# A change to a kernel

A Trainium2 kernel in raw Bass. Each change is traced through the code before it is run; then its result is given, and at the end why.

## The inputs

From the reference program:

~~~python
kernel_name = 'mk_gnn_resnorm_d4_gnn_r8_1c951b'
~~~

The reference program's inputs, by name, type and shape:

~~~text
x: float32 [12500, 32]
src: int32 [400000]
dst: int32 [400000]
edge_attr_3: float32 [400000, 3]
edge_weight: float32 [400000]
L0_gnn_W: float32 [32, 32]
L0_gnn_b: float32 [32]
L1_gnn_w: float32 [4, 32, 32]
L1_gnn_fc_w: float32 [1, 64]
L1_gnn_fc_b: float32 [1]
L1_gnn_bias: float32 [32]
L3_gnn_w1: float32 [1, 64]
L3_gnn_b1: float32 [64]
L3_gnn_w2: float32 [64, 384]
L3_gnn_b2: float32 [384]
~~~

## The kernel

This version passes the check below. Parts that the changes do not touch are left out, as marked.

~~~python
from contextlib import ExitStack, contextmanager
from math import pi, sqrt
import concourse.bass as bass
from concourse import mybir
F32 = mybir.dt.float32
I32 = mybir.dt.int32
U16 = mybir.dt.uint16
BF16 = mybir.dt.bfloat16
ALU = mybir.AluOpType
ACT = mybir.ActivationFunctionType
AX = mybir.AxisListType
P = 128
NODES = 12500
EDGES = 400000
F = 32
# ... lines 16 to 18 left out
BINS = -(-NODES // P)
# ... lines 20 to 23 left out
SLOTS = 4
# ... lines 25 to 35 left out
MUL = 8
# ... lines 37 to 42 left out
    def sem(name):
        made.append(nc.alloc_semaphore(name))
        return made[-1]
    k.sem = sem
# ... lines 47 to 52 left out
class Steps:
    def __init__(self, engine, semaphore):
        self.engine, self.semaphore, self.n = engine, semaphore, 0
    def restart(self):
        self.engine.sem_clear(self.semaphore)
        self.n = 0
    def step(self, instruction):
        instruction.then_inc(self.semaphore, 1)
        self.n += 1
        return self.n
    def wait(self, n=None):
        self.engine.wait_ge(self.semaphore, self.n if n is None else n)
def spread(ap, axis, n):
    ap = ap.unsqueeze(axis)
    shape = list(ap.shape)
    shape[axis] = n
    return ap.broadcast_to(shape)
def turn(i, slot, of):
    return i * (SLOTS // of) + slot // of + 1
# ... lines 72 to 74 left out
def setup(nc, k):
    with stage(nc, k) as ctx:
# ... lines 77 to 82 left out
        def _(pool):
# ... lines 84 to 88 left out
            pool.memset(k.before[:], 1.0).then_inc(cleared, 1)
# ... lines 90 to 98 left out
        def _(dve):
            dve.memset(k.x[:, BINS - 1, :], 0.0).then_inc(padded, 1)
            dve.wait_ge(made, 6)
            dve.tensor_scalar(k.half_less[:], k.iota[:], -1.0, 0.5, ALU.mult, ALU.add).then_inc(padded, 1)
# ... lines 103 to 122 left out
def pack_edges(nc, k, q):
    CHUNKS = 5
    CHUNK = COLS // CHUNKS
    with stage(nc, k) as ctx:
# ... lines 127 to 191 left out
        def _(dve):
# ... lines 193 to 214 left out
            for c in range(CHUNKS):
# ... lines 216 to 221 left out
                dve.tensor_reduce(norm[:, 0, :], square, AX.X, ALU.add).then_inc(squares_summed, 1)
# ... lines 223 to 239 left out
def sort_memory(nc, ctx, name):
# ... lines 241 to 245 left out
    q.count, q.total, q.start, q.first = (sb(n, [P, BINS]) for n in ("count", "total", "start", "first"))
# ... lines 247 to 249 left out
    q.bin_of, q.start_of, q.node_of = (sb(n, [P, TCOLS]) for n in ("bin_of", "start_of", "node_of"))
    q.entry = sb("entry_made", [P, TCOLS, 2], I32)
# ... lines 252 to 257 left out
def count_bins(act, k, q, steps):
    with act.Fori(0, BINS + 1) as b:
        act.sem_clear(steps)
        act.activation(q.mine[:].bitcast(BF16), q.bins[:], ACT.Sign, bias=k.half_less[:, bass.ds(b, 1)],
                       accum_out=q.signs[:, bass.ds(b, 1)]).then_inc(steps, 1)
        act.wait_ge(steps, 1)
def find_counts(dve, s, q):
    s.step(dve.tensor_scalar(q.signs[:], q.signs[:], float(COLS), 0.5, ALU.add, ALU.mult))
    s.wait()
    s.step(dve.tensor_tensor(q.count[:], q.signs[:, 0:BINS], q.signs[:, 1:BINS + 1], ALU.subtract))
    s.wait()
def sum_counts(pe, k, q, sums, summed):
    pe.matmul(sums[:, 0, 0:BINS], k.ones[:], q.count[:], start=True, stop=True)
    pe.matmul(sums[:, 1, 0:BINS], k.before[:], q.count[:], start=True, stop=True).then_inc(summed, 1)
def make_table(dve, s, k, q, sums):
# ... lines 273 to 275 left out
    s.step(dve.tensor_tensor_scan(q.start[:], one, q.total[:], 0.0, ALU.mult, ALU.add))
    s.wait()
    s.step(dve.tensor_tensor(q.start[:], q.start[:], q.total[:], ALU.subtract))
    s.wait()
    s.step(dve.scalar_tensor_tensor(q.first[:], q.start[:], -1.0, sums[:, 1, 0:BINS], ALU.add, ALU.add))
# ... lines 281 to 287 left out
    s.step(dve.tensor_tensor_scan(q.last_group[:], one, q.groups[:], 0.0, ALU.mult, ALU.add))
    s.wait()
    s.step(dve.tensor_tensor(q.shift[:], q.last_group[:], q.groups[:], ALU.subtract))
    s.wait()
    s.step(dve.scalar_tensor_tensor(q.shift[:], q.shift[:], -float(GROUP), q.start[:], ALU.mult, ALU.add))
    s.wait()
    s.step(dve.tensor_tensor(q.groups[:, 0:BINS - 1], q.shift[:, 1:BINS], q.shift[:, 0:BINS - 1],
                             ALU.subtract))
    s.step(dve.tensor_tensor(q.passed[:], spread(q.last_group[:, 0:BINS - 1], 1, TCOLS),
                             spread(k.group_no[:], 2, BINS - 1), ALU.is_le))
    s.wait()
    s.step(dve.tensor_tensor(q.shifted[:], q.passed[:], spread(q.groups[:, 0:BINS - 1], 1, TCOLS), ALU.mult))
    s.step(dve.tensor_reduce(q.bin_of[:], q.passed[:], AX.X, ALU.add))
    s.wait()
    s.step(dve.tensor_reduce(q.start_of[:], q.shifted[:], AX.X, ALU.add))
    s.wait()
    s.step(dve.scalar_tensor_tensor(q.start_of[:], k.group_no[:], float(GROUP), q.start_of[:],
                                    ALU.mult, ALU.add))
    s.wait()
    s.step(dve.tensor_scalar(q.entry[:, :, 0], q.start_of[:], float(EDGES), None, ALU.min))
    s.step(dve.tensor_copy(q.entry[:, :, 1], q.bin_of[:]))
    s.step(dve.tensor_scalar(q.node_of[:], q.bin_of[:], float(P), None, ALU.mult))
    s.wait()
def move_table(queue, k, q, name, made, stored, loaded):
    queue.wait_ge(made, 1)
    queue.dma_start(k.entry_dram[:, :].rearrange("(p c) e -> p c e", p=P), q.entry[:]).then_inc(stored, 16)
    queue.dma_start(k.node_dram[:].rearrange("(p c) -> p c", p=P), q.node_of[:]).then_inc(stored, 16)
    queue.wait_ge(stored, 32)
    queue.dma_start(k.entry[name][0:1, :, :], k.entry_dram.unsqueeze(0)).then_inc(loaded, 16)
    queue.dma_start(k.first_node[name][:], k.node_dram.partition_broadcast(P)).then_inc(loaded, 16)
    queue.wait_ge(loaded, 32)
def place_bin(dve, s, k, q, b):
    s.restart()
    s.step(dve.tensor_scalar(q.mine[:], q.bins[:], k.iota[:, bass.ds(b, 1)], None, ALU.is_equal))
    s.wait()
    s.step(dve.tensor_tensor_scan(q.running[:], k.ones[:, 0:1].broadcast_to([P, COLS]), q.mine[:],
                                  q.first[:, bass.ds(b, 1)], ALU.mult, ALU.add))
# ... lines 325 to 343 left out
RUN = 25
HALF = [13, 12]
AT = [0, 13]
# ... lines 347 to 354 left out
def stage_rows(sp, k, m, rows):
    def fetch(i, s):
        at = i * RUN + AT[s]
        sp.dma_start(m.index[s][:], k.place_i[:, bass.ds(at, HALF[s])]).then_inc(m.staged[s], 16)
        sp.dma_start(m.row[s][:], rows[:, bass.ds(at, HALF[s]), :]).then_inc(m.staged[s], 16)
# ... lines 360 to 365 left out
def write_rows(pool, m, table):
    with pool.Fori(0, ROUNDS):
        for s in range(2):
            pool.wait_ge(m.staged[s], 32)
            pool.sem_clear(m.staged[s])
# ... lines 371 to 376 left out
def order_by_dst(nc, k, q):
    with stage(nc, k) as ctx:
# ... lines 379 to 381 left out
        own, places_ready, copied = k.sem("dst_place_steps"), k.sem("dst_places_ready"), k.sem("dst_rows_copied")
        block = ctx.enter_context(nc.Block())
        def in_order(engine):
            return engine.value_load(k.in_order[0:1, 0:1], min_val=0, max_val=1) == 1
        @block.sync
        def _(sp):
            with sp.If(in_order(sp)):
                sp.dma_start(k.edges_by_dst[0:EDGES, :].rearrange("(p t) w -> p t w", p=P),
                             k.rows[:]).then_inc(copied, 16)
                sp.wait_ge(copied, 16)
# ... lines 392 to 395 left out
        def _(pool):
            with pool.If(in_order(pool)):
                pool.nop()
# ... lines 399 to 401 left out
        def _(dve):
            s = Steps(dve, own)
            with dve.If(in_order(dve)):
                dve.nop()
# ... lines 406 to 424 left out
def sum_messages(nc, k, table, q=None):
    first = q is not None
    width = F + 1 if first else F
    name = "weighted" if first else f"hop_{k.hops}"
    k.hops += 1
    with stage(nc, k) as ctx:
        def sb(n, shape, dt):
            return [ctx.enter_context(nc.sbuf_tensor(f"{name}_{n}{s}", shape, dt)) for s in range(SLOTS)]
        def sem(n):
            return [k.sem(f"{name}_{n}{s}") for s in range(SLOTS)]
# ... lines 435 to 438 left out
        message = sb("message", [P, PER, width], F32) if first else far
        weight = sb("weight", [P, PER], F32) if first else None
# ... lines 441 to 444 left out
        far_free = sem("far_free")
        message_ready = sem("message_ready")
        message_free = sem("message_free")
        part_ready = sem("part_ready")
        part_free = sem("part_free")
        weight_saved = sem("weight_saved") if first else None
        if first:
# ... lines 452 to 457 left out
        added = k.sem(f"{name}_added")
        cleared = k.sem(f"{name}_cleared")
        block = ctx.enter_context(nc.Block())
        entry, first_node = k.entry["by_dst"], k.first_node["by_dst"]
        @block.sync
        def _(sp):
            if first:
                sp.dma_start(k.place_i[:], k.in_src.rearrange("(p t) -> p t", p=P)).then_inc(src_loaded, 16)
            def load(i, s):
                at = sp.value_load(entry[0:1, bass.ds(i * SLOTS + s, 1), 0], min_val=0, max_val=EDGES)
                sp.dma_start(rows[s][:], k.edges_by_dst[bass.ds(at, GROUP), :].rearrange(
                    "(p j) w -> p j w", p=P)).then_inc(rows_in[s], 16)
            def retire(i, s):
                sp.wait_ge(rows_free[s], 1)
                sp.sem_clear(rows_free[s])
                if first:
                    sp.dma_start(k.weight_by_group[bass.ds(i * SLOTS + s, 1), :].rearrange(
# ... lines 475 to 483 left out
            if first:
# ... lines 485 to 487 left out
        def _(pool):
            for s in range(SLOTS):
                pool.sem_inc(far_free[s], 1)
            with pool.Fori(0, TURNS):
                for s in range(SLOTS):
                    pool.wait_ge(rows_in[s], 16)
                    pool.sem_clear(rows_in[s])
                    pool.wait_ge(far_free[s], 1)
                    pool.sem_clear(far_free[s])
# ... lines 497 to 502 left out
        def _(dve):
            own_steps = Steps(dve, own)
            dve.memset(k.sums[:], 0.0).then_inc(cleared, 1)
            if first:
# ... lines 507 to 511 left out
            if first:
# ... lines 513 to 520 left out
            def select(i, s, again=True):
# ... lines 522 to 524 left out
                own_steps.step(dve.tensor_scalar(local[s][:], rows[s][:, :, 1],
                                                 first_node[:, bass.ds(i * SLOTS + s, 1)], None,
                                                 ALU.subtract))
                if first:
                    own_steps.step(dve.tensor_tensor(message[s][:, :, 0:F], far[s][:],
                                                     spread(rows[s][:, :, 2], 2, F), ALU.mult))
# ... lines 531 to 534 left out
                own_steps.step(dve.tensor_tensor(hot[s][:], spread(k.iota[:], 1, PER),
                                                 spread(local[s][:], 2, P), ALU.is_equal))
                own_steps.wait()
                dve.sem_inc(message_ready[s], 1)
                dve.sem_inc(rows_free[s], 1)
                if first:
                    dve.sem_inc(far_free[s], 1)
            def accumulate(i, s):
                at = dve.value_load(entry[0:1, bass.ds(i * SLOTS + s, 1), 1], min_val=0, max_val=BINS - 1)
                dve.wait_ge(part_ready[s], i + 1)
                if s:
                    dve.wait_ge(added, s)
                sums = k.sums[:, bass.ds(at * (F + 1), width)]
                dve.tensor_tensor(sums, sums, part[s][:, 0:width], ALU.add).then_inc(added, 1)
                dve.wait_ge(added, s + 1)
                dve.sem_inc(part_free[s], 1)
            def one_turn(i, again=True):
                dve.sem_clear(added)
                for s in range(SLOTS):
                    select(i, s, again)
                    if s:
                        accumulate(i, s - 1)
                accumulate(i, SLOTS - 1)
            if not first:
# ... lines 559 to 580 left out
        def _(pe):
            def one_turn(i):
                for s in range(SLOTS):
                    pe.wait_ge(message_ready[s], i + 1)
                    if not first:
# ... lines 586 to 590 left out
                    last.then_inc(part_ready[s], 1)
                    pe.wait_ge(part_ready[s], i + 1)
                    pe.sem_inc(message_free[s], 1)
                    if not first:
                        pe.sem_inc(far_free[s], 1)
            if not first:
# ... lines 597 to 606 left out
        def _(act):
            if not first:
# ... lines 609 to 613 left out
def project(nc, k, name, source, depth, weights, width, finish):
    with stage(nc, k) as ctx:
        def sem(n):
            return k.sem(f"{name}_{n}")
# ... lines 618 to 621 left out
        rows_staged, rows_turned, copied, multiplied = sem("rows_staged"), sem("rows_turned"), sem("copied"), sem("multiplied")
# ... lines 623 to 636 left out
        def _(pe):
            with pe.Fori(0, BINS // BATCH) as i:
# ... lines 639 to 642 left out
                pe.wait_ge(copied, i + 1)
# ... lines 644 to 648 left out
        def _(act):
            with act.Fori(0, BINS // BATCH) as i:
                act.wait_ge(rows_turned, i + 1)
                act.copy(turned[:].rearrange("f b p -> f (b p)"),
                         turned_ps[0:depth, 0:BATCH * P]).then_inc(copied, 1)
def normalize(nc, k, name, before=None, after=None, store=()):
    with stage(nc, k) as ctx:
# ... lines 656 to 666 left out
        def _(dve):
            s = Steps(dve, own)
            if before:
                before(dve, s)
            s.step(dve.tensor_reduce(mean[:], k.x[:], AX.X, ALU.add))
            s.wait()
            s.step(dve.tensor_scalar(mean[:], mean[:], 1.0 / F, None, ALU.mult))
            s.wait()
            s.step(dve.tensor_tensor(centred[:], k.x[:], spread(mean[:], 2, F), ALU.subtract))
            s.wait()
            s.step(dve.tensor_tensor(square[:], centred[:], centred[:], ALU.mult))
            s.wait()
            dve.tensor_reduce(spread_of[:], square[:], AX.X, ALU.add).then_inc(variance_ready, 1)
# ... lines 680 to 682 left out
            s.step(dve.tensor_tensor(k.x[:], centred[:], spread(spread_of[:], 2, F), ALU.mult))
# ... lines 684 to 701 left out
def first_update(nc, k):
    sums = k.sums[:].rearrange("p (b w) -> p b w", w=F + 1)
    def source(dve, s, i, staged):
        s.step(dve.tensor_copy(staged[:], sums[:, bass.ds(i * BATCH, BATCH), 0:F]))
    def finish(dve, s, i, out):
        x = k.x[:, bass.ds(i * BATCH, BATCH), :]
        s.step(dve.tensor_tensor(k.update[:], out, spread(k.b0[:], 1, BATCH), ALU.add))
# ... lines 709 to 713 left out
    def after(dve, s):
        s.step(dve.tensor_copy(k.degree[:], sums[:, :, F]))
        s.step(dve.tensor_copy(k.far_rows[:, :, 0:F], k.x[:]))
        for half in range(2):
            s.step(dve.tensor_tensor(k.scorer_parts[:], k.w1_by_f[:],
                                     spread(k.fc[:, half * F:(half + 1) * F], 1, HEADS), ALU.mult))
            s.wait()
            s.step(dve.tensor_reduce(k.scorer[:, half * HEADS:(half + 1) * HEADS], k.scorer_parts[:],
                                     AX.X, ALU.add))
# ... lines 723 to 725 left out
    def scores_source(dve, s, i, staged):
        s.step(dve.tensor_copy(staged[:], k.x[:, bass.ds(i * BATCH, BATCH), :]))
    def scores_finish(dve, s, i, out):
        s.step(dve.tensor_scalar(k.own_score[:, bass.ds(i * BATCH, BATCH), :], out[:, :, 0:HEADS],
                                 k.fcb[:], None, ALU.add))
        s.step(dve.tensor_copy(k.far_rows[:, bass.ds(i * BATCH, BATCH), F + 1:F + 1 + HEADS],
# ... lines 732 to 742 left out
def bound_scores(nc, k):
    with stage(nc, k) as ctx:
# ... lines 745 to 754 left out
        def _(dve):
            s = Steps(dve, own)
            a_dst = k.far_rows[:, :, F + 1:F + 1 + HEADS].rearrange("p b h -> p h b")
            s.step(dve.tensor_reduce(extremes[:, 0:HEADS], a_dst, AX.X, ALU.max))
            s.step(dve.tensor_reduce(extremes[:, HEADS:], a_dst, AX.X, ALU.min))
            s.wait()
            s.step(dve.tensor_scalar(extremes[:, HEADS:], extremes[:, HEADS:], -1.0, None, ALU.mult))
# ... lines 762 to 764 left out
            s.step(dve.tensor_reduce(extreme[:], turned[0:2 * HEADS, 0:P], AX.X, ALU.max))
# ... lines 766 to 771 left out
            s.step(dve.tensor_tensor(reach[:], k.own_score[:], spread(extremes[:, 0:HEADS], 1, BINS), ALU.add))
            s.wait()
            s.step(dve.tensor_reduce(width[:, HEADS:], width[:, 0:HEADS], AX.X, ALU.max))
            terms = k.node_terms[:].rearrange("p (b t) -> p b t", t=2 * HEADS)
            s.step(dve.tensor_copy(terms[:, :, 0:HEADS], k.own_score[:]))
            s.step(dve.scalar_tensor_tensor(terms[:, :, HEADS:], reach[:], 0.2, reach[:], ALU.mult, ALU.max))
# ... lines 778 to 787 left out
def attend(nc, k):
    W = F + 1
    with stage(nc, k) as ctx:
        def sb(n, shape, dt, count):
            return [ctx.enter_context(nc.sbuf_tensor(f"att_{n}{s}", shape, dt)) for s in range(count)]
        def sem(n, count):
            return [k.sem(f"att_{n}{s}") for s in range(count)]
# ... lines 795 to 813 left out
        gathered, far_free = sem("gathered", SLOTS), sem("far_free", SLOTS)
        hot_ready, absent_ready = sem("hot_ready", 2), sem("absent_ready", 2)
# ... lines 816 to 821 left out
        message_ready, part_ready, part_free = sem("message_ready", 2), sem("part_ready", 2), sem("part_free", 2)
# ... lines 823 to 838 left out
        entry, first_node = k.entry["by_src"], k.first_node["by_src"]
        def load_rows(sp):
            for s in range(SLOTS):
                sp.sem_inc(rows_free[s], 1)
            with sp.Fori(0, TURNS) as i:
                for s in range(SLOTS):
                    at = sp.value_load(entry[0:1, bass.ds(i * SLOTS + s, 1), 0], min_val=0, max_val=EDGES)
                    sp.wait_ge(rows_free[s], 1)
                    sp.sem_clear(rows_free[s])
                    sp.dma_start(rows[s][:], k.edges_by_src[bass.ds(at, GROUP), :].rearrange(
                        "(p j) w -> p j w", p=P)).then_inc(rows_in[s], 16)
        def gather_far(pool):
            for s in range(SLOTS):
                pool.sem_inc(far_free[s], 1)
            with pool.Fori(0, TURNS):
                for s in range(SLOTS):
                    pool.wait_ge(rows_in[s], 16)
                    pool.sem_clear(rows_in[s])
                    pool.wait_ge(far_free[s], 1)
                    pool.sem_clear(far_free[s])
# ... lines 859 to 863 left out
        def general_vector(dve):
# ... lines 865 to 870 left out
            def select(i, s):
# ... lines 872 to 874 left out
                own_steps.step(dve.tensor_scalar(local[c][:], rows[s][:, :, 1],
                                                 first_node[:, bass.ds(i * SLOTS + s, 1)], None,
                                                 ALU.subtract))
                own_steps.wait()
                own_steps.step(dve.tensor_tensor(hot[c][:], spread(k.iota[:], 1, PER),
                                                 spread(local[c][:], 2, P), ALU.is_equal))
                own_steps.wait()
                dve.sem_inc(hot_ready[c], 1)
                dve.sem_inc(rows_free[s], 1)
            def mask(i, s):
                c = s % 2
                dve.wait_ge(absent_ready[c], turn(i, s, 2))
                dve.tensor_tensor(masked[c][:], spread(absent[c][:], 2, HEADS),
                                  spread(far[s][:, :, W:W + HEADS], 3, P), ALU.add).then_inc(masked_ready[c], 1)
            def raise_maximum(i, s, at):
                c = s % 2
                own_steps.restart()
                own_score = k.own_score[:].rearrange("p b h -> p (b h)")[:, bass.ds(at * HEADS, HEADS)]
                maximum = k.maximum[:, bass.ds(at * HEADS, HEADS)]
                dve.wait_ge(masked_turned[c], turn(i, s, 2))
                own_steps.step(dve.tensor_reduce(top[c][:, 0, :], masked_ps[:], AX.X, ALU.max))
# ... lines 896 to 900 left out
                own_steps.step(dve.scalar_tensor_tensor(top[c][:, 2, :], top[c][:, 1, :], 0.2, top[c][:, 1, :],
                                                        ALU.mult, ALU.max))
# ... lines 903 to 906 left out
                own_steps.step(dve.tensor_tensor(top[c][:, 3, :], maximum, node_terms[c][:, HEADS:2 * HEADS],
                                                 ALU.subtract))
# ... lines 909 to 912 left out
            def edge_scores(i, s):
                c = s % 2
                own_steps.restart()
                dve.wait_ge(terms_spread[c], turn(i, s, 2))
# ... lines 917 to 919 left out
                own_steps.step(dve.scalar_tensor_tensor(score[c][:, 1], score[c][:, 0], 0.2, score[c][:, 0],
                                                        ALU.mult, ALU.max))
                own_steps.wait()
                own_steps.step(dve.tensor_tensor(score[c][:, 0], score[c][:, 1],
                                                 terms_ps[:, :, HEADS:2 * HEADS], ALU.subtract))
# ... lines 925 to 929 left out
            def messages(i, s):
                c = s % 2
                own_steps.restart()
                dve.wait_ge(share_ready[c], turn(i, s, 2))
                own_steps.step(dve.tensor_tensor(
                    message[c][:].rearrange("p j (h w) -> p j h w", h=HEADS),
                    spread(far[s][:, :, 0:W], 2, HEADS), spread(share[c][:], 3, W), ALU.mult))
                own_steps.wait()
                dve.sem_inc(message_ready[c], 1)
                dve.sem_inc(far_free[s], 1)
            def accumulate(i, s, at):
                c = s % 2
                own_steps.restart()
                sums = k.attention[:, bass.ds(at * (HEADS * W), HEADS * W)]
                own_steps.step(dve.tensor_tensor(scaled[:], sums.rearrange("p (h w) -> p h w", h=HEADS),
                                                 spread(rescale[c][:], 2, W), ALU.mult))
                dve.wait_ge(part_ready[c], turn(i, s, 2))
                own_steps.wait()
                own_steps.step(dve.tensor_tensor(sums, scaled[:].rearrange("p h w -> p (h w)"),
                                                 part[c][:, 0:HEADS * W], ALU.add))
                own_steps.wait()
                dve.sem_inc(part_free[c], 1)
            with dve.Fori(0, TURNS) as i:
                for s in range(0, SLOTS, 2):
                    at = [dve.value_load(entry[0:1, bass.ds(i * SLOTS + s + d, 1), 1],
                                         min_val=0, max_val=BINS - 1) for d in range(2)]
# ... lines 956 to 959 left out
                    raise_maximum(i, s, at[0])
                    raise_maximum(i, s + 1, at[1])
# ... lines 962 to 965 left out
                    accumulate(i, s, at[0])
                    accumulate(i, s + 1, at[1])
        def general_tensor(pe):
# ... lines 969 to 971 left out
            def turn_hot(i, s):
                c = s % 2
                pe.wait_ge(hot_ready[c], turn(i, s, 2))
                if s:
                    pe.wait_ge(hot_copied[(s - 1) % 2], turn(i, s - 1, 2))
# ... lines 977 to 979 left out
            def turn_masked(i, s):
                c = s % 2
                pe.wait_ge(masked_ready[c], turn(i, s, 2))
# ... lines 983 to 988 left out
            def spread_terms(i, s):
                c = s % 2
                pe.wait_ge(terms_ready[c], turn(i, s, 2))
                pe.wait_ge(hot_copied[c], turn(i, s, 2))
# ... lines 993 to 997 left out
            def sum_nodes(i, s):
                c = s % 2
                pe.wait_ge(message_ready[c], turn(i, s, 2))
                pe.wait_ge(part_free[c], turn(i, s, 2))
# ... lines 1002 to 1004 left out
                last.then_inc(part_ready[c], 1)
# ... lines 1006 to 1015 left out
        def general_scalar(act):
            def hide(i, s):
                c = s % 2
                act.wait_ge(hot_ready[c], turn(i, s, 2))
                act.activation(absent[c][:], hot[c][:], ACT.Copy, bias=-BIG, scale=BIG).then_inc(absent_ready[c], 1)
            def copy_hot(i, s):
                c = s % 2
                act.wait_ge(hot_in_psum[c], turn(i, s, 2))
                act.copy(hot_turned[c][:], hot_ps[:]).then_inc(hot_copied[c], 1)
            def exponents(i, s):
                c = s % 2
                act.wait_ge(terms_ready[c], turn(i, s, 2))
                act.activation(rescale[c][:], top[c][:, 3, :], ACT.Exp)
                act.wait_ge(score_ready[c], turn(i, s, 2))
# ... lines 1030 to 1038 left out
        def bounded_vector(dve):
# ... lines 1040 to 1044 left out
            def select(i, s):
                own_steps.restart()
                dve.wait_ge(gathered[s], (i + 1) * (16 * PER))
                own_steps.step(dve.tensor_scalar(b_local[s][:], rows[s][:, :, 1],
                                                 first_node[:, bass.ds(i * SLOTS + s, 1)], None,
                                                 ALU.subtract))
                own_steps.wait()
                own_steps.step(dve.tensor_tensor(b_hot[s][:], spread(k.iota[:], 1, PER),
                                                 spread(b_local[s][:], 2, P), ALU.is_equal))
# ... lines 1054 to 1056 left out
            def edge_scores(i, s):
# ... lines 1058 to 1062 left out
                own_steps.step(dve.scalar_tensor_tensor(b_score[s][:, 1], b_score[s][:, 0], 0.2,
                                                        b_score[s][:, 0], ALU.mult, ALU.max))
                own_steps.wait()
                own_steps.step(dve.tensor_tensor(b_score[s][:, 0], b_score[s][:, 1],
                                                 b_terms[s % 2][:, :, HEADS:2 * HEADS], ALU.subtract))
# ... lines 1068 to 1072 left out
            def messages(i, s):
                own_steps.restart()
                dve.wait_ge(b_share_ready[s], i + 1)
                own_steps.step(dve.tensor_tensor(
                    b_message[s][:].rearrange("p j (h w) -> p j h w", h=HEADS),
                    spread(far[s][:, :, 0:W], 2, HEADS), spread(b_share[s][:], 3, W), ALU.mult))
                own_steps.wait()
                dve.sem_inc(b_message_ready[s], 1)
                dve.sem_inc(far_free[s], 1)
            def accumulate(i, s):
                at = dve.value_load(entry[0:1, bass.ds(i * SLOTS + s, 1), 1], min_val=0, max_val=BINS - 1)
                dve.wait_ge(b_part_ready[s], i + 1)
                if s:
                    dve.wait_ge(b_added, s)
                sums = k.attention[:, bass.ds(at * (HEADS * W), HEADS * W)]
                dve.tensor_tensor(sums, sums, part[s % 2][:, 0:HEADS * W], ALU.add).then_inc(b_added, 1)
                dve.wait_ge(b_added, s + 1)
                dve.sem_inc(part_free[s % 2], 1)
            with dve.Fori(0, TURNS) as i:
                dve.sem_clear(b_added)
                for s in range(SLOTS + 1):
                    if s < SLOTS:
                        select(i, s)
                    if s >= 1:
                        edge_scores(i, s - 1)
                        if s >= 2:
                            accumulate(i, s - 2)
                        messages(i, s - 1)
                accumulate(i, SLOTS - 1)
        def bounded_tensor(pe):
# ... lines 1103 to 1107 left out
            def spread_terms(i, s):
                at = pe.value_load(entry[0:1, bass.ds(i * SLOTS + s, 1), 1], min_val=0, max_val=BINS - 1)
                pe.wait_ge(b_hot_copied[s], i + 1)
                pe.wait_ge(b_terms_read[s], i + 1)
                for j in range(PER):
                    last = pe.matmul(b_terms[s % 2][:, j, 0:2 * HEADS], b_turned[s][:, j * P:(j + 1) * P],
                                     k.node_terms[:, bass.ds(at * 8, 8)], start=True, stop=True)
                last.then_inc(b_terms_spread[s], 1)
            def sum_nodes(i, s):
                pe.wait_ge(b_message_ready[s], i + 1)
                pe.wait_ge(part_free[s % 2], turn(i, s, 2))
# ... lines 1119 to 1144 left out
        def bounded(engine):
            return engine.value_load(k.bounded[0:1, 0:1], min_val=0, max_val=1) == 1
# ... lines 1147 to 1170 left out
def attention_update(nc, k):
    W = F + 1
    sums = k.attention[:].rearrange("p (b h w) -> p b h w", h=HEADS, w=W)
    def source(dve, s, i, staged):
        part = sums[:, bass.ds(i * BATCH, BATCH), :, :]
        s.step(dve.tensor_scalar(k.denominator[:], part[:, :, :, F], 1e-30, float(HEADS), ALU.max, ALU.mult))
# ... lines 1177 to 1179 left out
        for h in range(HEADS):
            s.step(dve.tensor_tensor(staged[:, :, h * F:(h + 1) * F], part[:, :, h, 0:F],
                                     k.share[:, :, h:h + 1].broadcast_to([P, BATCH, F]), ALU.mult))
    def finish(dve, s, i, out):
        x = k.x[:, bass.ds(i * BATCH, BATCH), :]
        s.step(dve.tensor_tensor(k.update[:], out, spread(k.bias1[:], 1, BATCH), ALU.add))
# ... lines 1186 to 1201 left out
    def after(dve, s):
        s.step(dve.scalar_tensor_tensor(k.hop_rows[:], k.x[:], 0.0, spread(k.inverse[:], 2, F),
                                        ALU.max, ALU.mult))
    normalize(nc, k, "norm1", after=after, store=[(k.hop_dram[0], k.hop_rows)])
def between_hops(nc, k):
    sums = k.sums[:].rearrange("p (b w) -> p b w", w=F + 1)[:, :, 0:F]
    with stage(nc, k) as ctx:
# ... lines 1209 to 1211 left out
        def _(dve):
            s = Steps(dve, own)
            s.step(dve.tensor_tensor(k.hop_rows[:], k.hop_rows[:], sums, ALU.add))
            for _ in range(2):
                s.wait()
                s.step(dve.tensor_tensor(k.hop_rows[:], k.hop_rows[:], spread(k.inverse[:], 2, F), ALU.mult))
# ... lines 1218 to 1226 left out
def after_hops(nc, k):
    sums = k.sums[:].rearrange("p (b w) -> p b w", w=F + 1)[:, :, 0:F]
    def before(dve, s):
        s.step(dve.tensor_tensor(k.hop_rows[:], k.hop_rows[:], sums, ALU.add))
        s.wait()
        s.step(dve.tensor_tensor(k.hop_rows[:], k.hop_rows[:], spread(k.inverse[:], 2, F), ALU.mult))
# ... lines 1233 to 1235 left out
    normalize(nc, k, "norm2", before=before, store=[(k.hop_dram[0], k.x)])
def radial_weights(nc, k):
    scalar_norm = sqrt(4 * pi) / sqrt(2 * MUL)
    vector_norm = sqrt(4 * pi) * sqrt(3.0) / sqrt(4 * MUL)
# ... lines 1240 to 1244 left out
    with stage(nc, k) as ctx:
# ... lines 1246 to 1248 left out
        def _(dve):
            s = Steps(dve, own)
            a = k.radial[:, 0:256].rearrange("h (q m) -> h q m", m=2 * MUL)
            b = k.radial[:, 256:384].rearrange("h (q v) -> h q v", v=MUL)
            def paths(n):
                return k.w3[:, n * 64:(n + 1) * 64].rearrange("h (u v) -> h u v", v=MUL)
            vector_paths = k.w3[:, 192:384].rearrange("h (u v l) -> h u v l", v=MUL, l=3)
            for out, of, scale in (
# ... lines 1257 to 1262 left out
                s.step(dve.tensor_scalar(out, of, scale, None, ALU.mult))
            s.wait()
            s.step(dve.scalar_tensor_tensor(b[:, 0:8, :], vector_paths[:, :, :, 2],
                                            -vector_norm * tensor / 3, b[:, 0:8, :], ALU.mult, ALU.add))
            s.wait()
def convolve(nc, k):
    with stage(nc, k) as ctx:
        def sb(n, shape, count):
            return [ctx.enter_context(nc.sbuf_tensor(f"conv_{n}{s}", shape, F32)) for s in range(count)]
        def sem(n, count):
            return [k.sem(f"conv_{n}{s}") for s in range(count)]
# ... lines 1274 to 1279 left out
        minus_local = sb("minus_local", [P, PER], 2)
        along = sb("along", [P, PER, MUL, 3], 2)
        factors = sb("factors", [P, PER, 2 * MUL], 2)
        products_a = sb("products_a", [P, PER, 2 * MUL, 2 * MUL], 1)[0]
        folded_a = sb("folded_a", [P, PER, 2 * MUL, MUL], 1)[0]
        products_b = sb("products_b", [P, 3, PER, 2 * MUL, MUL], 1)[0]
        message = sb("message", [P, PER, 5, MUL], 2)
        sum_b = sb("sum_b", [P, 5, PER, 2 * MUL], 2)
        crossed = sb("crossed", [P, 2, 3, PER, MUL], 2)
        radial_a = ctx.enter_context(nc.psum_tensor("conv_radial_a", [P, 2, PER, 256], F32))
        radial_b = ctx.enter_context(nc.psum_tensor("conv_radial_b", [P, 2, PER, 128], F32))
        part = [ctx.enter_context(nc.psum_tensor(f"conv_part{s}", [P, 512], F32)) for s in range(2)]
        rows_in, rows_free = sem("rows_in", SLOTS), sem("rows_free", SLOTS)
        gathered, far_free = sem("gathered", SLOTS), sem("far_free", SLOTS)
        weights_in, weights_free = sem("weights_in", SLOTS), sem("weights_free", SLOTS)
# ... lines 1295 to 1301 stand in the diff
        own, copied, ones_set = (sem(n, 1)[0] for n in ("vector_steps", "scalar_steps", "ones_set"))
        block = ctx.enter_context(nc.Block())
        entry, first_node = k.entry["by_dst"], k.first_node["by_dst"]
        def turns(engine, one_turn):
            one_turn(0, True, False)
            with engine.Fori(1, TURNS - 1) as i:
                one_turn(i, False, False)
            one_turn(TURNS - 1, False, True)
        @block.sync
        def _(sp):
            for s in range(SLOTS):
                sp.sem_inc(rows_free[s], 2)
                sp.sem_inc(weights_free[s], 1)
            with sp.Fori(0, TURNS) as i:
                for s in range(SLOTS):
                    at = sp.value_load(entry[0:1, bass.ds(i * SLOTS + s, 1), 0], min_val=0, max_val=EDGES)
                    sp.wait_ge(rows_free[s], 2)
                    sp.sem_clear(rows_free[s])
                    sp.dma_start(rows[s][:], k.edges_by_dst[bass.ds(at, GROUP), :].rearrange(
                        "(p j) w -> p j w", p=P)).then_inc(rows_in[s], 16)
                    sp.wait_ge(weights_free[s], 1)
                    sp.sem_clear(weights_free[s])
                    sp.dma_start(weights[s][:].rearrange("h p j -> h (p j)").unsqueeze(1),
                                 k.weight_by_group[bass.ds(i * SLOTS + s, 1), :].partition_broadcast(HIDDEN)
                                 ).then_inc(weights_in[s], 16)
        @block.gpsimd
        def _(pool):
            for s in range(SLOTS):
                pool.sem_inc(far_free[s], 2)
# ... lines 1331 to 1336 left out
            def gather_and_fold(s, fold=True):
                pool.wait_ge(rows_in[s], 16)
                pool.sem_clear(rows_in[s])
                pool.wait_ge(far_free[s], 2)
                pool.sem_clear(far_free[s])
# ... lines 1342 to 1345 left out
            def fold_products():
                pool.wait_ge(products_made, 1)
                pool.sem_clear(products_made)
                pool.tensor_tensor(folded_a[:], products_a[:, :, :, 0:MUL], products_a[:, :, :, MUL:2 * MUL],
                                   ALU.add).then_inc(folded, 1)
            for s in range(AHEAD):
                gather_and_fold(s, fold=False)
            for s in range(AHEAD, SLOTS):
                gather_and_fold(s)
            with pool.Fori(1, TURNS):
                for s in range(SLOTS):
                    gather_and_fold(s)
            for s in range(AHEAD):
                fold_products()
        @block.scalar
        def _(act):
            for c in range(2):
                act.activation(hidden[c][HIDDEN:HIDDEN + 1, :, :],
# ... lines 1364 to 1370 stand in the diff
                act.wait_ge(weights_in[slot], (i + s // SLOTS) * 16 + 16)
                if again:
                    act.wait_ge(radial_ready[c], turn(i, s - 2, 2))
                act.activation(hidden[c][0:HIDDEN, :, :], weights[slot][:], ACT.Relu,
                               bias=k.b3a[:], scale=k.w3a[:]).then_inc(hidden_ready[c], 1)
            def hidden_done(i, s):
                act.wait_ge(hidden_ready[s % 2], turn(i, s, 2))
                act.sem_inc(weights_free[s % SLOTS], 1)
            def wrap(i, s):
                c = s % 2
                act.wait_ge(sum_b_ready[c], turn(i, s, 2))
                act.copy(sum_b[c][:, 3:5, :, MUL:2 * MUL],
                         sum_b[c][:, 0:2, :, MUL:2 * MUL]).then_inc(sum_b_wrapped[c], 1)
            def one_turn(i, first, last):
                for s in range(SLOTS):
                    c = s % 2
                    ahead = not (last and s == SLOTS - 1)
                    if ahead:
# ... lines 1389 to 1396 stand in the diff
                    act.wait_ge(copied, 1)
                    act.sem_inc(factors_ready[c], 1)
                    act.sem_inc(far_free[s], 1)
                    act.wait_ge(copied, 2)
                    act.sem_inc(rows_free[s], 1)
                    for j in range(PER):
                        act.activation(away[:, j, :], k.iota[:], ACT.Abs,
                                       bias=minus_local[c][:, j:j + 1]).then_inc(copied, 1)
                    if not (first and s == 0):
# ... lines 1406 to 1415 stand in the diff
            turns(act, one_turn)
            wrap(TURNS - 1, SLOTS - 1)
        @block.tensor
        def _(pe):
            for c in range(2):
                pe.sem_inc(radial_free[c], 1)
            def radial(i, s):
                c = s % 2
                pe.wait_ge(hidden_ready[c], turn(i, s, 2))
                pe.wait_ge(radial_free[c], turn(i, s, 2))
                for j in range(PER):
                    pe.matmul(radial_a[:, c, j, :], hidden[c][:, :, j], k.radial[:, 0:256], start=True, stop=True)
                    last = pe.matmul(radial_b[:, c, j, :], hidden[c][:, :, j], k.radial[:, 256:384],
                                     start=True, stop=True)
                last.then_inc(radial_ready[c], 1)
            def sum_nodes(i, s):
                c = s % 2
                pe.wait_ge(hot_ready[c], turn(i, s, 2))
                pe.wait_ge(message_ready[c], turn(i, s, 2))
                pe.wait_ge(part_free[c], turn(i, s, 2))
# ... lines 1436 to 1439 left out
                last.then_inc(part_ready[c], 1)
            def one_turn(i, first, last):
                for s in range(SLOTS):
                    if not (last and s == SLOTS - 1):
                        radial(i, s + 1)
                    if not (first and s == 0):
                        sum_nodes(i, s - 1)
            radial(0, 0)
            turns(pe, one_turn)
            sum_nodes(TURNS - 1, SLOTS - 1)
        @block.vector
        def _(dve):
            steps = Steps(dve, own)
            step, wait = steps.step, steps.wait
            step(dve.memset(k.sums[:], 0.0))
            wait()
            for c in range(2):
                dve.sem_inc(part_free[c], 1)
            def finish_a(i, s):
                c = s % 2
                dve.wait_ge(folded, i * SLOTS + s + 1)
# ... lines 1461 to 1470 stand in the diff
                return message[s % 2][:, :, 1:4, :].rearrange("p j o u -> p o j u")
            def along_r(s):
                return step(dve.tensor_tensor(vector_out(s), turned(s, 0),
                                              spread(message[s % 2][:, :, 4, :], 1, 3), ALU.mult))
            def add_own(s):
# ... lines 1476 to 1491 stand in the diff
                c, f = s % 2, far[s]
                p = s - 1
                vectors = f[:, :, MUL:F].rearrange("p j (v o) -> p j v o", o=3)
                dve.wait_ge(gathered[s], (i + 1) * (16 * PER))
# ... lines 1496 to 1508 stand in the diff
                dve.wait_ge(radial_ready[c], turn(i, s, 2))
                wait(n_factors)
                n_products = step(dve.tensor_tensor(
# ... lines 1512 to 1573 stand in the diff
    def before(dve, s):
        s.step(dve.tensor_tensor(k.x[:, :, 0:MUL], k.x[:, :, 0:MUL], sums[:, :, 0:MUL], ALU.add))
        vectors = k.x[:, :, MUL:F].rearrange("p b (u o) -> p b u o", o=3)
        s.step(dve.tensor_tensor(vectors, vectors,
                                 sums[:, :, MUL:F].rearrange("p b (o u) -> p b u o", o=3), ALU.add))
        s.wait()
    normalize(nc, k, "norm3", before=before, store=[(k.out, k.x)])
def gnn_kernel(nc, x, src, dst, edge_attr_3, edge_weight, L0_gnn_W, L0_gnn_b, L1_gnn_w, L1_gnn_fc_w,
               L1_gnn_fc_b, L1_gnn_bias, L3_gnn_w1, L3_gnn_b1, L3_gnn_w2, L3_gnn_b2, out):
    k = Memory()
    k.in_x, k.in_src, k.in_dst, k.in_attr, k.in_weight = x, src, dst, edge_attr_3, edge_weight
    k.in_w0, k.in_b0, k.in_w1, k.in_fc, k.in_fcb, k.in_bias1 = (
        L0_gnn_W, L0_gnn_b, L1_gnn_w, L1_gnn_fc_w, L1_gnn_fc_b, L1_gnn_bias)
    k.in_w3a, k.in_b3a, k.in_w3b, k.in_b3b = L3_gnn_w1, L3_gnn_b1, L3_gnn_w2, L3_gnn_b2
    k.out = out
# ... lines 1589 to 1598 left out
    with ExitStack() as ctx:
        def sb(name, shape, dt=F32):
            return ctx.enter_context(nc.sbuf_tensor(name, shape, dt))
        k.iota, k.ident, k.before, k.ones = (sb(n, [P, P]) for n in ("iota", "ident", "before", "ones"))
# ... lines 1603 to 1613 left out
        k.entry = {n: sb(f"entry_{n}", [1, TABLE, 2], I32) for n in ("by_dst",)}
# ... lines 1615 to 1627 left out
        k.entry["by_src"] = sb("entry_by_src", [1, TABLE, 2], I32)
        k.first_node["by_src"] = sb("first_node_by_src", [P, TABLE])
        with nc.sbuf_tensor("sums_first", [P, BINS * (F + 1)], F32) as k.sums, \
                nc.sbuf_tensor("far_rows_sb", [P, BINS, FAR], F32) as k.far_rows:
            with ExitStack() as sorting:
                by_src = sort_memory(nc, sorting, "src")
                by_src.place = sorting.enter_context(nc.sbuf_tensor("src_place", [P, COLS], F32))
                by_src.running = sorting.enter_context(nc.sbuf_tensor("src_running", [P, COLS], F32))
# ... lines 1636 to 1673 left out
~~~

## The check

Each version is built for the chip and then run in the instruction-level simulator with its race detector on. The run must end, and the outputs must be finite and agree with the reference within bounds. A version can fail by a data race, a semaphore race, a deadlock, NaN or inf, wrong values, a read of memory that it has not written, or a refusal by the build. The simulator fills memory that was never written with NaN and refuses most reads of bytes that still belong to an earlier tile. The race detector takes semaphore waits and drains, with what follows from them, as order. Queue order serves between TensorE's matmuls and transposes, except in the row-tile case below; on another engine it does not order a compute instruction's write after an earlier compute instruction's read, whatever the distance. It also counts as data races, when nothing orders them, two engines on one PSUM bank and 32-partition quadrant, reads included; two matmuls from different row tiles of one tiling mode into one bank and quadrant; and two Pool instructions in which different Q7 cores both read or both write the same 16 partitions, the cores being counted from each operand's start partition. A wait on an engine's compute instruction covers its earlier compute instructions. Most reads of SBUF or PSUM bytes last written under another tensor's name are refused, padding included.

## Change 1, to the kernel above

~~~diff
--- before.py
+++ after.py
@@ -1295,7 +1295,7 @@
         hidden_ready = sem("hidden_ready", 2)
         radial_ready, radial_free = sem("radial_ready", 2), sem("radial_free", 2)
         factors_ready, factors_free = sem("factors_ready", 2), sem("factors_free", 2)
-        hot_ready, hot_free = sem("hot_ready", 2), sem("hot_free", 2)
+        hot_ready = sem("hot_ready", 2)
         sum_b_ready, sum_b_wrapped = sem("sum_b_ready", 2), sem("sum_b_wrapped", 2)
         message_ready, part_ready, part_free = sem("message_ready", 2), sem("part_ready", 2), sem("part_free", 2)
         products_made, folded = sem("products_made", 1)[0], sem("folded", 1)[0]
@@ -1364,7 +1364,6 @@
                                k.ident[HIDDEN:HIDDEN + 1, 0:1].unsqueeze(2).broadcast_to([1, P, PER]),
                                ACT.Copy, bias=1.0, scale=0.0).then_inc(ones_set, 1)
                 act.sem_inc(factors_free[c], 1)
-                act.sem_inc(hot_free[c], 1)
             act.wait_ge(ones_set, 2)
             def hide(i, s, again):
                 c, slot = s % 2, s % SLOTS
@@ -1389,8 +1388,6 @@
                         hide(i, s + 1, again=not (first and s == 0))
                     act.wait_ge(gathered[s], (i + 1) * (16 * PER))
                     act.wait_ge(factors_free[c], turn(i, s, 2))
-                    act.nop()
-                    act.sem_clear(copied)
                     act.copy(factors[c][:, :, 0:MUL], far[s][:, :, 0:MUL]).then_inc(copied, 1)
                     act.activation(minus_local[c][:], rows[s][:, :, 1], ACT.Identity,
                                    bias=first_node[:, bass.ds(i * SLOTS + s, 1)], scale=-1.0).then_inc(copied, 1)
@@ -1406,10 +1403,12 @@
                         wrap(i, s - 1)
                     if ahead:
                         hidden_done(i, s + 1)
-                    act.wait_ge(hot_free[c], turn(i, s, 2))
+                    if not (first and s < 2):
+                        act.wait_ge(part_ready[c], turn(i, s - 2, 2))
                     act.wait_ge(copied, 2 + PER)
                     act.activation(hot[c][:], away[:], ACT.Relu, bias=k.ones[:, 0:1], scale=-1.0
                                    ).then_inc(hot_ready[c], 1)
+                    act.sem_clear(copied)
                     act.wait_ge(hot_ready[c], turn(i, s, 2))
             hide(0, 0, again=False)
             hidden_done(0, 0)
@@ -1461,10 +1460,12 @@
                 return step(dve.tensor_reduce(
                     message[c][:, :, 0:5:4, :], folded_a[:].rearrange("p j (h q) m -> p j h q m", h=2),
                     AX.X, ALU.add))
-            def finish_b(s):
-                return step(dve.tensor_reduce(
-                    sum_b[s % 2][:, 0:3].rearrange("p o j q -> p (o j q)"),
-                    products_b[:].rearrange("p o j q v -> p (o j q) v"), AX.X, ALU.add))
+            def finish_b(i, s):
+                dve.wait_ge(radial_free[s % 2], turn(i, s, 2) + 1)
+                dve.sem_inc(far_free[s % SLOTS], 1)
+                dve.tensor_reduce(sum_b[s % 2][:, 0:3].rearrange("p o j q -> p (o j q)"),
+                                  products_b[:].rearrange("p o j q v -> p (o j q) v"),
+                                  AX.X, ALU.add).then_inc(sum_b_ready[s % 2], 1)
             def turned(s, at):
                 return spread(rows[s % SLOTS][:, :, 3 + at:6 + at].rearrange("p j o -> p o j"), 3, MUL)
             def vector_out(s):
@@ -1476,16 +1477,16 @@
                 return step(dve.tensor_tensor(vector_out(s), vector_out(s),
                                               sum_b[s % 2][:, 0:3, :, 0:MUL], ALU.add))
             def add_cross(s, part_no, op):
-                return step(dve.tensor_tensor(vector_out(s), vector_out(s), crossed[s % 2][:, part_no], op))
+                return dve.tensor_tensor(vector_out(s), vector_out(s), crossed[s % 2][:, part_no], op)
             def cross(s, part_no, r_at, g_at):
                 c = s % 2
                 return step(dve.tensor_tensor(crossed[c][:, part_no], turned(s, r_at),
                                               sum_b[c][:, g_at:g_at + 3, :, MUL:2 * MUL], ALU.mult))
-            def accumulate(i, s):
-                c = s % 2
-                at = dve.value_load(entry[0:1, bass.ds(i * SLOTS + s, 1), 1], min_val=0, max_val=BINS - 1)
+            def bin_of(i, s):
+                return dve.value_load(entry[0:1, bass.ds(i * SLOTS + s, 1), 1], min_val=0, max_val=BINS - 1)
+            def accumulate(i, s, at):
+                c = s % 2
                 dve.wait_ge(part_ready[c], turn(i, s, 2))
-                dve.sem_inc(hot_free[c], 1)
                 sums = k.sums[:, bass.ds(at * (F + 1), F)]
                 return step(dve.tensor_tensor(sums, sums, part[c][:, 0:F], ALU.add))
             def one_group(i, s, before, added):
@@ -1496,13 +1497,14 @@
                 n_along = step(dve.tensor_tensor(along[c][:], vectors, spread(rows[s][:, :, 3:6], 2, MUL),
                                                  ALU.mult))
                 if before:
-                    n_b = finish_b(p)
+                    finish_b(i, p)
+                if added:
+                    at = bin_of(i, s - 2)
+                if before:
                     n_a = finish_a(i, p)
                 wait(n_along)
                 n_factors = step(dve.tensor_reduce(factors[c][:, :, MUL:2 * MUL], along[c][:], AX.X, ALU.add))
                 if before:
-                    wait(n_b)
-                    dve.sem_inc(sum_b_ready[p % 2], 1)
                     wait(n_a)
                     n_out = along_r(p)
                 dve.wait_ge(factors_ready[c], turn(i, s, 2))
@@ -1512,62 +1514,57 @@
                     products_a[:], radial_a[:, c].rearrange("p j (q m) -> p j q m", m=2 * MUL),
                     spread(factors[c][:], 2, 2 * MUL), ALU.mult))
                 if before:
-                    wait(n_out)
-                    n_out = add_own(p)
                     dve.wait_ge(sum_b_wrapped[p % 2], turn(i, p, 2))
                     cross(p, 0, 1, 2)
                     n_cross = cross(p, 1, 2, 1)
+                    wait(n_out)
+                    n_out = add_own(p)
                 def product_b(o):
-                    return step(dve.tensor_tensor(
+                    return dve.tensor_tensor(
                         products_b[:, o], radial_b[:, c].rearrange("p j (q v) -> p j q v", v=MUL),
-                        spread(vectors[:, :, :, o], 2, 2 * MUL), ALU.mult))
-                product_b(0)
+                        spread(vectors[:, :, :, o], 2, 2 * MUL), ALU.mult)
+                step(product_b(0))
                 wait(n_products)
                 dve.sem_inc(products_made, 1)
                 dve.sem_inc(factors_free[c], 1)
                 if before:
-                    wait(n_cross)
+                    wait(n_out)
                     dve.sem_inc(rows_free[p % SLOTS], 1)
-                    n_out = add_cross(p, 0, ALU.add)
-                product_b(1)
+                    n_out = step(add_cross(p, 0, ALU.add))
+                if added:
+                    n_added = accumulate(i, s - 2, at)
+                step(product_b(1))
                 if before:
                     wait(n_out)
-                    n_out = add_cross(p, 1, ALU.subtract)
-                n_last = product_b(2)
-                if before:
-                    wait(n_out)
-                    dve.sem_inc(message_ready[p % 2], 1)
-                if added:
-                    n_added = accumulate(i, s - 2)
-                wait(n_last)
-                dve.sem_inc(radial_free[c], 1)
-                dve.sem_inc(far_free[s], 1)
+                    add_cross(p, 1, ALU.subtract).then_inc(message_ready[p % 2], 1)
                 if added:
                     wait(n_added)
                     dve.sem_inc(part_free[c], 1)
+                product_b(2).then_inc(radial_free[c], 1)
             def one_turn(i, first, last):
                 steps.restart()
                 for s in range(SLOTS):
                     one_group(i, s, before=not (first and s == 0), added=not (first and s < 2))
+                wait()
             turns(dve, one_turn)
             steps.restart()
             i, s = TURNS - 1, SLOTS - 1
-            n_b, n_a = finish_b(s), finish_a(i, s)
-            wait(n_b)
-            dve.sem_inc(sum_b_ready[s % 2], 1)
+            finish_b(i, s)
+            n_a = finish_a(i, s)
             wait(n_a)
             along_r(s)
             dve.wait_ge(sum_b_wrapped[s % 2], turn(i, s, 2))
             cross(s, 0, 1, 2)
             cross(s, 1, 2, 1)
-            for add in (add_own, lambda s: add_cross(s, 0, ALU.add), lambda s: add_cross(s, 1, ALU.subtract)):
-                wait()
-                add(s)
             wait()
-            dve.sem_inc(message_ready[s % 2], 1)
-            accumulate(i, s - 1)
+            add_own(s)
             wait()
-            accumulate(i, s)
+            step(add_cross(s, 0, ALU.add))
+            wait()
+            add_cross(s, 1, ALU.subtract).then_inc(message_ready[s % 2], 1)
+            accumulate(i, s - 1, bin_of(i, s - 1))
+            wait()
+            accumulate(i, s, bin_of(i, s))
             wait()
 def last_update(nc, k):
     sums = k.sums[:].rearrange("p (b w) -> p b w", w=F + 1)[:, :, 0:F]
~~~

### Trace

1. The diff, in order.
 - `hot_free` is no longer allocated.
 - ACT's initial increments of `hot_free` go.
 - ACT's `nop` and `sem_clear(copied)` before the factor copy go.
 - ACT waits on `part_ready[c]` instead of `hot_free[c]` before writing `hot[c]`, and `copied` is cleared after that activation.
 - `finish_b` takes `i`, waits on `radial_free`, increments `far_free`, and its reduce increments `sum_b_ready`.
 - `add_cross` loses its step. `bin_of` is split out of `accumulate`, whose `hot_free` increment goes.
 - In `one_group`, `add_own` moves behind the crosses, `accumulate` moves ahead of `product_b(1)`, the last cross increments `message_ready`, and `product_b(2)` increments `radial_free`.
 - `one_turn` ends with `wait()`, and the tail is rewritten.

2. `hot[c]`, ACT writing over PE's stationary or moving data. The new wait is `part_ready[c] >= turn(i, s - 2, 2)`. At (0,2) this is 0+0+1 = 1, the end of `sum_nodes(0,0)`. At (1,0) it is 2+(-1)+1 = 2, and the even groups 0 and 2 of turn 0 have given two. At (i,1), floor(-1/2) = -1 gives 2i, the count after (i-1,3). Groups (0,0) and (0,1) have no earlier reader. The increment rides on PE's last matmul, so all reads of `hot[c]` are over. DVE formerly relayed the same fact; PE now gives it directly.

3. `copied`. Per group it receives 2 + PER increments, and `wait_ge(copied, 2 + PER)` precedes the hot activation. Is the new clear ordered after every increment and wait? The hot activation increments `hot_ready`, not `copied`, so nothing is outstanding when the clear comes. All waits on `copied` are ACT's own and earlier in its program. The next increment is issued after the clear. The first group starts from the fresh value 0, as the other counters of this stage do. The removed `nop` ordered no memory. `away` is rewritten only after the retained `wait_ge(hot_ready[c], ...)`. It closes.

4. `radial_free` numbers. PE puts 1 in each; `product_b(2).then_inc(radial_free[c], 1)` adds one per group. After (0,0) the value is 2, and `finish_b(0,0)` wants `turn(0,0,2) + 1` = 2. At p = -1 in turn i, the index is `radial_free[1]`, wanted 2i+1; the odd groups before it number 2i, plus 1. In the tail, (T-1,3) wants 2T+1 and has it. PE's initial increment precedes the matmuls whose `radial_ready` DVE waits for, so no other increment can meet the value.

5. What that wait covers. `product_b(2)` is the newest DVE work of the group, so products 0 and 1 and `add_cross(...,1)` are covered too. `products_b` is therefore written before the reduce reads it. PE's rewriting of `radial_a[:, c]` and `radial_b[:, c]` two groups later waits for the same semaphore, behind `products_a` as well, so no bank is shared.

6. Can `product_b(0)` of group s overwrite `products_b` while `finish_b(p)` still reads it, since that reduce no longer steps? `finish_a` is issued after it, and `wait(n_a)` comes before `product_b(0)`. The wait on the later instruction covers the earlier reduce. It also covers the RAW on `sum_b` for the crosses and `add_own`.

7. `sum_b[p%2]` being overwritten: its readers at p-2 were the crosses and `add_own`, passed by `wait(n_out)` two groups back, and ACT's wrap, passed by `sum_b_wrapped`. ACT's wrap writes columns 3:5 only after `sum_b_ready`, which follows those waits.

8. Reordered adds. `along_r` gives `n_out`; the crosses do not touch `message`; `wait(n_out)` precedes `add_own`. The new `n_out` is numbered after both crosses, so the next `wait(n_out)` covers the crosses' writes and their reads of `rows[p]`. Only then is `rows_free[p]` raised. `add_cross(0)` is stepped and awaited before `add_cross(1)`. Its completion, carried by `message_ready`, covers all message writes.

9. `crossed[c]` is next written two groups later. The unstepped read by `add_cross(1)` in group s lies before `product_b(2)`, and group s+1's `finish_b` waits for that product. The write-after-read is closed.

10. `message[p%2]` is rewritten by `finish_a(p)` in group s. PE's reader was group s-3, and `accumulate(i, (s-1)-2)` in group s-1 waited for its `part_ready`. For s=3 in turn 0 that is group 0, accumulated in group 2. In the tail it is group 1 of the last turn, accumulated in group 3.

11. `far_free`. DVE's increment of slot p now comes in group s, after the `radial_free` wait, so `along` and the three products have read `far[p]`. For s=0 the index -1 % 4 = 3 is right. ACT gives the other unit, and Pool still needs 2. Could lateness deadlock? Gather of group g, four ahead, needs DVE to start group g-3. That needs group g-4 to finish, whose `finish_a` needs fold g-5. Pool has folded to g-1-AHEAD if gather precedes fold; AHEAD lies within SLOTS by the loop, so g-5 is included. `finish_b` stands ahead of `finish_a`, so the increment does not need fold g-4. The exact lines of the gather body are left out.

12. `accumulate(s-2)` now precedes `message_ready(p)`. PE's order is radial(s), sum_nodes(s-2), radial(s+1), sum_nodes(s-1). sum_nodes(s-2) needs message s-2, given in DVE group s-1, hot s-2, and `part_free` from accumulating s-4. None needs message s-1. ACT's hot(s) needs only part s-2, and its wrap(s-1) precedes hot(s). No cycle appears.

13. `k.sums` and `part_free`: each accumulation is stepped, `wait(n_added)` precedes `part_free`, and the next accumulation comes a group later. In the tail a `wait()` stands between the two. For (T-1,3) PE wants `part_free[1]` = 2T, and has 1 + (2T-1).

14. Step restart: `wait()` at a turn's end passes `self.n`, whose last step is `product_b(1)`. Later instructions use other semaphores, so `sem_clear(own)` meets no pending increment. The `at` value is guarded by the same `added` condition at both places, and its index (i*4 + s-2) is the group that is accumulated.

15. Weighing: no fault was found. The riskiest new access is the unstepped reduce over `products_b` with its successor `product_b(0)`, closed by `wait(n_a)`; its input is closed by the `radial_free` wait. The moved clear of `copied` is next and closes through `wait_ge(copied, 2 + PER)`. The forecast is a pass, with residual doubt in the unseen gather lines.

Verdict before the run: it passes the check (chance of passing: 87 in 100).

### Result

The version passed the check.

## Why change 1 passed

A near version failed with a semaphore race:

~~~text
SemaphoreRace: DVE (I-6188) clears semaphore 148:conv_vector_steps0 from 48 to 0 but is not ordered after these increments of it, which may then land after it:
  DVE (I-6439) (incremented it to 48)
~~~

From that version to this one:

~~~diff
--- before.py
+++ after.py
@@ -1389,5 +1389,4 @@
                     act.wait_ge(gathered[s], (i + 1) * (16 * PER))
                     act.wait_ge(factors_free[c], turn(i, s, 2))
-                    act.sem_clear(copied)
                     act.copy(factors[c][:, :, 0:MUL], far[s][:, :, 0:MUL]).then_inc(copied, 1)
                     act.activation(minus_local[c][:], rows[s][:, :, 1], ACT.Identity,
@@ -1410,4 +1409,5 @@
                     act.activation(hot[c][:], away[:], ACT.Relu, bias=k.ones[:, 0:1], scale=-1.0
                                    ).then_inc(hot_ready[c], 1)
+                    act.sem_clear(copied)
                     act.wait_ge(hot_ready[c], turn(i, s, 2))
             hide(0, 0, again=False)
@@ -1543,10 +1543,9 @@
                 product_b(2).then_inc(radial_free[c], 1)
             def one_turn(i, first, last):
-                wait()
                 steps.restart()
                 for s in range(SLOTS):
                     one_group(i, s, before=not (first and s == 0), added=not (first and s < 2))
+                wait()
             turns(dve, one_turn)
-            wait()
             steps.restart()
             i, s = TURNS - 1, SLOTS - 1
~~~

`Steps.wait()` takes its value from `self.n` when the program is built, and a `Fori` body is built once for all its trips. This comes from the code. Turn 0 is built apart: its group 0 lacks the `before` part, and its groups 0 and 1 lack the `added` part. Its steps number 5 + 11 + 12 + 12 = 40, while a full turn has 4 × 12 = 48.

In the near version `wait()` stood at the top of `one_turn`, ahead of `steps.restart()`. In the loop body it was therefore built as a wait for 40. From the second trip on, the counter came from a 48-step body, so the wait for 40 did not cover that body's last steps. The body's own `wait(n_added)` in group 3 covers 47 of them, so the 48th increment could be outstanding at the clear. The message fits: the clear, I-6188, goes "from 48 to 0" and is not ordered after I-6439, which "incremented it to 48". By the count, step 48 is the last `step(product_b(1))` of the body. The other difference, the place of `sem_clear(copied)`, does not touch this semaphore.

Here `wait()` ends `one_turn`, so each copy waits for its own total: 40, 48, 48. Each later clear then follows every increment. The clear before turn 0 follows the `wait()` on the `memset` step. `product_b(2)` and the last `add_cross` may still run at the clear, but they increment `radial_free` and `message_ready`.

The rule that an increment must be ordered before a clear comes from the message. The chip was not run.

The trace in hindsight. The forecast was right. Step 14 decided it: the `wait()` at a turn's end covers `product_b(1)`, the last step. It did not count 40 against 48 or note that the `Fori` body is built once, so the difference that breaks the near version went unstated.

Step 12 is false in "ACT's hot(s) needs only part s-2": the activation also waits on `act.wait_ge(copied, 2 + PER)`. No cycle follows from that.

Step 5's "so no bank is shared" rests on the left-out value of `PER`, and its semaphore argument does not show how the two halves of `radial_a` and `radial_b` fall on banks. Step 11 rests on the left-out gather lines. The pass settles both doubts for the simulator. The recounted values in steps 2, 4, 10 and 13 hold.

To carry over. When a build-time step counter is waited on and cleared around a hardware loop with a peeled first turn, compute the value built into the body's wait and compare it with the body's own step total, since a wait placed before the clear at the top takes the peeled turn's count.
